# A change to a kernel

A Trainium2 kernel in raw Bass. Each change is traced through the code before it is run; then its result is given, and at the end why.

## The inputs

From the reference program:

~~~python
kernel_name = 'mk_perceiver_d1_seqx_r8_a4fb94'
~~~

The reference program's inputs, by name, type and shape:

~~~text
x: float32 [4, 128, 128]
ctx_1024: float32 [4, 2048, 128]
mask_1x1xSxS2_ff0: float32 [1, 1, 128, 2048]
L0_xattn_Wq: float32 [128, 128]
L0_xattn_bq: float32 [128]
L0_xattn_Wk: float32 [128, 128]
L0_xattn_bk: float32 [128]
L0_xattn_Wv: float32 [128, 128]
L0_xattn_bv: float32 [128]
L0_xattn_Wo: float32 [128, 128]
L0_xattn_bo: float32 [128]
L0_attn_W_in: float32 [128, 128]
L0_attn_W_out: float32 [128, 128]
L0_attn_Wp: float32 [384, 128]
L0_attn_bp: float32 [384]
L0_attn_alpha_log: float32 [128]
L0_attn_delta_bias: float32 [128]
L0_attn_log_gamma: float32 []
L0_ffn_w1: float32 [512, 128]
L0_ffn_b1: float32 [512]
L0_ffn_w2: float32 [128, 512]
L0_ffn_b2: float32 [128]
~~~

## The kernel

This version passes the check below. Parts that the changes do not touch are left out, as marked.

~~~python
import concourse.bass as bass
from concourse import mybir
from contextlib import ExitStack
import math
F32 = mybir.dt.float32
BF16 = mybir.dt.bfloat16
I32 = mybir.dt.int32
ALU = mybir.AluOpType
ACT = mybir.ActivationFunctionType
AX = mybir.AxisListType
P = 128
HEAD_COLS = 9
SQUARINGS = 24
SQ_PERIOD = 3
TINY = 1e-30
LN_EPS = 1e-5
EPS = 1e-12
EPS_A = 1e-4
def perceiver_block(nc, x, ctx_in, mask, Wq, bq, Wk, bk, Wv, bv, Wo, bo, W_in, W_out, Wp, bp,
                    alpha_log, delta_bias, log_gamma, w1, b1, w2, b2, ident_in, gather_in, head_rows_in, out):
    B, T, D = x.shape
    KEYS = ctx_in.shape[1]
    HEADS = 16
    HD = D // HEADS
    PAIRS = HEADS // 2
    CHUNKS = KEYS // 512
    KT = KEYS // P
    HID = w1.shape[0]
    HB = HID // P
    TOK = B * T
    UNITS = PAIRS * CHUNKS
    LEAD = 8
    assert (T, D, CHUNKS, B, HD) == (128, 128, 4, 4, 8)
    K_BLOCKS = (0, 1, 2, 0, 1, 0)
    Q_BLOCKS = (0, 0, 0, 1, 1, 2)
    MAX_ROW = 16 * len(Q_BLOCKS)
    BK, BQ, BV, ALPHA, DBIAS, BP0, B1_0, VECS = 0, 1, 2, 3, 4, 5, 8, 12
    ctx = ExitStack()
    with ctx:
        def sb(name, shape, dt=F32):
            return ctx.enter_context(nc.sbuf_tensor(name, shape, dt))
        sems = {}
        def sem(name):
            sems[name] = ctx.enter_context(nc.semaphore(name))
            return sems[name]
        ident = sb("ident", [P, P])
        ident_bf = sb("ident_bf", [P, P], BF16)
        head_rows = sb("head_rows", [P, 2])
        gather = sb("gather", [P, 2 * HEAD_COLS])
# ... lines 50 to 52 left out
        w_nat = sb("w_nat", [P, 7, D])
# ... lines 54 to 57 left out
        W_IN, W_OUT, W_P, W_Q, W_O = 0, 1, 2, 5, 6
# ... lines 59 to 62 left out
        log_gain = sb("log_gain", [P, 1])
        bo_rows = sb("bo_rows", [P, D])
        b2_rows = sb("b2_rows", [P, D])
# ... lines 66 to 76 left out
        q_rows = sb("q_rows", [P, PAIRS, B, 2, T], BF16)
# ... lines 78 to 91 left out
        rden = sb("rden", [P, 2, 2])
        o_nat = w1_nat
        mask_sb = sb("mask_sb", [P, KEYS])
        select = sb("select", [P, 3, PAIRS, MAX_ROW], BF16)
# ... lines 96 to 99 left out
        power = sb("power", [P, 2, 2, P])
        sq_junk = sb("sq_junk", [P, 2, P])
        fro = sb("fro", [P, 2])
# ... lines 103 to 108 left out
        ps = ctx.enter_context(nc.psum_tensor("ps", [P, 8, 512], F32))
# ... lines 110 to 115 left out
        STATE = q32[:, :]
        ld = {n: sem("ld_" + n) for n in ("ident", "x", "kv", "vec", "ssm", "w", "head_rows", "mlp", "mask", "rows", "gather", "log_gain", "wp")}
# ... lines 118 to 128 left out
        pow_ready = sem("pow_ready")
        fro_ready = sem("fro_ready")
# ... lines 131 to 143 left out
        oT_ready = sem("oT_ready")
        o_turned = sem("o_turned")
        rden_ready = sem("rden_ready")
        o_ready = sem("o_ready")
        stored = sem("stored")
        def once(name):
            return sems[name] if name in sems else sem(name)
        def wait(eng, s, value):
            if isinstance(value, int) and value <= 0:
                return
            eng.wait_ge(s, value)
        def hold(eng, s, value):
            wait(eng, s, value)
            if not isinstance(value, int):
                eng.sem_inc(once("passed_a_hold"))
        def chunk_before(b, c, lag):
            if c >= lag:
                return b, c - lag
            return None if isinstance(b, int) and b == 0 else (b - 1, c - lag + CHUNKS)
        def loop_batches(eng, body):
            body(0)
            with eng.Fori(1, B - 1) as b:
                body(b)
            body(B - 1)
        block = ctx.enter_context(nc.Block())
        @block.sync
        def _(sp):
            def load_ctx(b, c):
                if not isinstance(b, int) or b > 0:
                    wait(sp, ctx_turned, 4 * (b - 1) + c + 1)
                sp.dma_start(ctx_buf[:, c, :, :],
                             ctx_in[bass.ds(b, 1), 512 * c:512 * c + 512, :].rearrange(
                                 "b (p j) d -> p (b j) d", j=4)).then_inc(ctx_loaded[c], 16)
            sp.dma_start(w_kv[:, 0, :], Wk).then_inc(ld["kv"], 16)
            load_ctx(0, 0)
            sp.dma_start(w_kv[:, 1, :], Wv).then_inc(ld["kv"], 16)
            load_ctx(0, 1)
            sp.dma_start(x_sb[:, :, :], x.rearrange("b t d -> t b d")).then_inc(ld["x"], 16)
            load_ctx(0, 2)
            load_ctx(0, 3)
            sp.dma_start(w_nat[:, W_P:W_P + 3, :], Wp.rearrange("(a p) d -> p a d", p=P)).then_inc(ld["wp"], 16)
            sp.dma_start(w1_nat[:, :, :], w1.rearrange("(a p) d -> p a d", p=P)).then_inc(ld["mlp"], 16)
            sp.dma_start(w2_nat[:, :], w2).then_inc(ld["mlp"], 16)
            def load_pair(b, p, blocks=range(len(K_BLOCKS))):
                slot = p % 4
                wait(sp, keyscores_ready, 2 * CHUNKS * (PAIRS * b + p - 3))
                for block in blocks:
                    part = K_BLOCKS[block]
                    sp.dma_start(k_rows[16 * block:16 * block + 16, slot, :],
                                 k_parts[16 * p:16 * p + 16, part, bass.ds(b * KEYS, KEYS)]
                                 ).then_inc(k_rows_loaded[slot], 16)
            for c in range(CHUNKS):
                load_ctx(1, c)
            sp.dma_start(mask_sb[:, :], mask.rearrange("a b q k -> (a b q) k")).then_inc(ld["mask"], 16)
            half = len(K_BLOCKS) // 2
            sp.wait_ge(once("k_pads_ready"), 1)
            for n in range(2 * CHUNKS, B * CHUNKS):
                load_ctx(n // CHUNKS, n % CHUNKS)
                i = n - 2 * CHUNKS
                if i == 0:
                    sp.wait_ge(k3_ready, CHUNKS)
                load_pair(0, i // 2, range(half * (i % 2), half * (i % 2) + half))
            def pairs(b, first=0):
                sp.wait_ge(k3_ready, CHUNKS * b + CHUNKS)
                for p in range(first, PAIRS):
                    load_pair(b, p)
            pairs(0, 4)
            with sp.Fori(1, B) as b:
                pairs(b)
            sp.wait_ge(once("out_ready"), 1)
            sp.dma_start(out.rearrange("b t d -> t b d"), xn[:, :, :]).then_inc(stored, 16)
            sp.wait_ge(stored, 16)
        @block.tensor
        def _(pe):
            pe.wait_ge(ld["ident"], 16)
            def turn(dst, src):
                return pe.transpose(dst, src, ident[:, :])
            pe.wait_ge(ld["kv"], 32)
            for i in range(2):
# ... lines 223 to 226 left out
            def turn_ctx(b, c):
                n = 4 * b + c
                wait(pe, ctxT_ready, n)
                pe.wait_ge(ctx_loaded[c], 16 * b + 16)
                for j in range(4):
                    t = turn(ps[:, 0, P * j:P * j + P], ctx_buf[:, c, j, :])
                t.then_inc(ctx_turned, 1)
            def project_k(b, c):
                n = 4 * b + c
                pe.wait_ge(ctxT_ready, n + 1)
                wait(pe, k1_ready, n - 1)
                wait(pe, r1_ready, n - 1)
                pe.matmul(ps[:, 2 + c % 2, :], kvT[:, 0, :], ctxT[:, c % 2, :], start=True, stop=True
                          ).then_inc(k_done, 1)
            def project_v(b, c):
                wait(pe, v_ready, 4 * b + c - 1)
                for j in range(4):
                    t = pe.matmul(ps[:, 4 + c % 2, P * j:P * j + P], ctxT[:, c % 2, P * j:P * j + P], kvT[:, 1, :],
                                  start=True, stop=True)
                t.then_inc(v_done, 1)
            def square(b, at):
                k, norms = 6 * b + at, 2 * b + at // SQ_PERIOD
                if at % SQ_PERIOD == 0:
                    pe.wait_ge(fro_ready, 2 * norms + 2)
                    pe.matmul(ps[:, 7, 0:2], ones[:, :], fro[:, :], start=True, stop=True
                              ).then_inc(fro_summed, 1)
                pe.wait_ge(pow_ready, k + 1)
                for w in range(2):
                    t = pe.matmul(ps[:, 6, P * w:P * w + P], power[:, at % 2, w, :], power[:, at % 2, w, :],
                                  start=True, stop=True)
                t.then_inc(sq_done, 1)
            def place_q(b, c):
                pair = CHUNKS * (b - 1) + c
                pe.wait_ge(once("q_bank_free"), 2 * pair + 1)
                for part in range(3):
                    t = pe.matmul(ps[0:MAX_ROW, 1, :],
                                  select[:, part, bass.ds(pair, 1), :].rearrange("k p m -> k (p m)"),
                                  q_parts[:, part, :], start=part == 0, stop=part == 2)
                t.then_inc(once("q_placed"), 1)
            def turn_weights(first, n, s):
                for i in range(n):
                    t = turn(ps[:, 1, P * i:P * i + P], w_nat[:, first + i, :])
                t.then_inc(s, 1)
            def prep(b, extra):
                at = 0
                for c in range(CHUNKS):
                    last = chunk_before(b, c, 1)
                    turn_ctx(b, c)
                    square(b, at)
                    at += 1
                    if last:
                        project_k(*last)
                    if c % 2 == 1:
                        square(b, at)
                        at += 1
                    if last:
                        project_v(*last)
                    extra(b, c)
            def extra_first(b, c):
                if c == 0:
                    pe.wait_ge(once("kvT_ready"), 1)
                    pe.wait_ge(ld["wp"], 16)
                    turn_weights(0, 4, once("w_turned"))
                elif c == 1:
                    pe.wait_ge(once("wT_ready"), 1)
                    pe.wait_ge(ld["w"], 32)
                    turn_weights(4, 3, once("w_turned"))
                elif c == 2:
                    pe.wait_ge(once("wT_ready"), 2)
                    pe.wait_ge(once("xn_ready"), B)
                    for i in range(B):
                        t = turn(ps[:, 1, P * i:P * i + P], xn[:, i, :])
                    t.then_inc(once("xn_turned"), 1)
                else:
                    pe.wait_ge(once("xnT_ready"), 1)
                    pe.matmul(ps[:, 1, :], wT[:, W_Q, :], xnT[:, :], start=True, stop=True).then_inc(once("q_done"), 1)
            def extra_last(b, c):
                if c < 2:
# ... lines 305 to 312 left out
                elif c == 2:
                    pe.wait_ge(once("w2T_ready"), 1)
                    pe.wait_ge(once("mask_abs_ready"), 1)
                    turn(ps[0:1, 1, 0:P], mask_abs[:, :]).then_inc(once("mask_turned"), 1)
            pe.wait_ge(ld["ssm"], 32)
            for w in range(2):
                t = pe.matmul(ps[:, 6, P * w:P * w + P], w_nat[:, w, :], w_nat[:, w, :], start=True, stop=True)
# ... lines 320 to 326 left out
            project_k(B - 1, CHUNKS - 1)
            pe.wait_ge(pow_ready, SQUARINGS + 1)
            for w in range(2):
                t = pe.matmul(ps[:, 6, P * w:P * w + P], gram[:, w, :], power[:, 0, w, :], start=True, stop=True)
            t.then_inc(once("ray_done"), 1)
            project_v(B - 1, CHUNKS - 1)
            def mask_query(bank, c):
                pe.matmul(ps[:, bank, :], ident[:, :], mask_sb[:, 512 * c:512 * c + 512].rearrange(
                    "q (p j) -> q j p", j=4), start=True, stop=False)
            def mask_key(dst, c, j, first):
                keys = mask_sb[:, 512 * c:512 * c + 512].rearrange("q (p j) -> q j p", j=4)
                pe.matmul(dst, keys[:, j, :], ident[:, :], start=first, stop=False, skip_group_check=True)
            def scores(b, u, masked):
                p, c = divmod(u, CHUNKS)
                slot = p % 4
                if c == 0:
                    pe.wait_ge(k_rows_loaded[slot], 16 * len(K_BLOCKS) * (2 * b + p // 4 + 1))
                wait(pe, pmax_ready, UNITS * b + u - 1)
                bank = 2 * (u % 2)
                if masked:
# ... lines 347 to 352 left out
            def turn_max(b, p):
                pe.wait_ge(split_step, 4 * (PAIRS * b + p) + 4)
                wait(pe, o_ready, PAIRS * b + p - 1)
                for h in range(2):
                    t = pe.matmul(ps[:, 6 + p % 2, 128 + P * h:128 + P * h + P], max_cols[:, p % 2, h, :],
                                  ident_bf[:, :], start=True, stop=True)
                t.then_inc(max_turned, 1)
            def keyscores(b, u, masked):
# ... lines 361 to 363 left out
                for half in range(2):
                    wait(pe, probs_ready, 2 * (UNITS * b + u) - 1 + half)
                    for j in (2 * half, 2 * half + 1):
                        dst = ps[:, 4 + half, 2 * P * (j % 2):2 * P * (j % 2) + 2 * P]
# ... lines 368 to 375 left out
            def pv(b, u):
                p, c = divmod(u, CHUNKS)
                if c == 0:
                    pe.wait_ge(v_now_ready, PAIRS * b + p + 1)
                    wait(pe, o_ready, PAIRS * b + p - 1)
                    pe.wait_ge(q_max_ready, PAIRS * b + p + 1)
                pe.wait_ge(probs_ready, 2 * (UNITS * b + u) + 2)
# ... lines 383 to 390 left out
            def turn_out(b, p):
                pe.wait_ge(oT_ready, PAIRS * b + p + 1)
                pe.matmul(ps[:, 6 + p % 2, 384:384 + 2 * HEAD_COLS], oT_sb[:, p % 2, :], gather[:, :],
                          start=True, stop=True).then_inc(o_turned, 1)
            def attend(masked):
                for u in range(2):
# ... lines 397 to 436 left out
            pe.wait_ge(once("ident_bf_ready"), 1)
            pe.wait_ge(ld["gather"], 16)
            pe.wait_ge(once("q_pads_ready"), 2)
            any_mask = pe.value_load(mask_flag[0:1, 0:1], min_val=0, max_val=1)
            with pe.If(any_mask > 0):
                attend(True)
            with pe.Else():
                attend(False)
            pe.wait_ge(o_ready, B * PAIRS)
            for b in range(B):
                t = turn(ps[:, 0, P * b:P * b + P], o_nat[:, b, :])
            t.then_inc(once("oN_turned"), 1)
            pe.wait_ge(once("oNT_ready"), 1)
            for b in range(B):
                t = pe.matmul(ps[:, 1, P * b:P * b + P], xnT[:, P * b:P * b + P], wT[:, W_O, :], start=True, stop=True)
            t.then_inc(once("attn_done"), 1)
            pe.wait_ge(once("ln2_ready"), B)
# ... lines 454 to 456 left out
            pe.wait_ge(once("ln2T_ready"), 1)
            for i, bank in ((W_P, 3), (W_P + 1, 4), (W_P + 2, 5), (W_IN, 6)):
                pe.matmul(ps[:, bank, :], wT[:, i, :], xnT[:, :], start=True, stop=True
                          ).then_inc(once("ssm_done"), 1)
            pe.wait_ge(once("yhat_ready"), 1)
            for b in range(B):
                t = pe.matmul(ps[:, 7, P * b:P * b + P], q_r1[:, P * b:P * b + P], wT[:, W_OUT, :],
                              start=True, stop=True)
            t.then_inc(once("y_done"), 1)
# ... lines 466 to 471 left out
                pe.matmul(ps[:, 1 + i, :], w1T[:, i, :], xnT[:, :], start=True, stop=True
                          ).then_inc(once("h_done"), 1)
            for i in range(HB):
                pe.wait_ge(once("gelu_ready"), i + 1)
                for b in range(B):
                    t = pe.matmul(ps[:, 5, P * b:P * b + P], probs[:, i, 0, P * b:P * b + P], w2T[:, i, :],
                                  start=(i == 0 and b == 0), stop=(i == HB - 1), skip_group_check=True)
            t.then_inc(once("mlp_done"), 1)
        @block.scalar
        def _(act):
            act.dma_start(ident[:, :], ident_in).then_inc(ld["ident"], 16)
            rows = lambda v: v.rearrange("(a p) -> a p", p=P)
            for v, at in ((bk, BK), (bq, BQ), (bv, BV), (alpha_log, ALPHA), (delta_bias, DBIAS), (bp, BP0), (b1, B1_0)):
                n = v.shape[0] // P
                act.dma_start(vec_nat[at:at + n, :], rows(v)).then_inc(ld["vec"], 16)
            act.dma_start(w_nat[:, W_IN, :], W_in).then_inc(ld["ssm"], 16)
            act.dma_start(w_nat[:, W_OUT, :], W_out).then_inc(ld["ssm"], 16)
            act.dma_start(w_nat[:, W_Q, :], Wq).then_inc(ld["w"], 16)
            act.dma_start(w_nat[:, W_O, :], Wo).then_inc(ld["w"], 16)
            act.dma_start(head_rows[:, :], head_rows_in).then_inc(ld["head_rows"], 16)
            spread = lambda v: v.rearrange("(a n) -> a n", a=1).broadcast_to((P, D))
            act.dma_start(bo_rows[:, :], spread(bo)).then_inc(ld["rows"], 16)
            act.dma_start(b2_rows[:, :], spread(b2)).then_inc(ld["rows"], 16)
            act.dma_start(log_gain[:, :], log_gamma.broadcast_to((P, 1))).then_inc(ld["log_gain"], 16)
            act.dma_start(gather[:, :], gather_in).then_inc(ld["gather"], 16)
            def copy(dst, src, s, n=1):
                act.activation(dst, src, ACT.Copy).then_inc(s, n)
            act.wait_ge(once("kv_turned"), 1)
            copy(kvT[:, :, :].rearrange("p a d -> p (a d)"), ps[:, 1, 0:2 * P], once("vec_ready"))
            copy(vec[:, :], ps[:, 1, 2 * P:2 * P + VECS], once("kvT_ready"))
            def copy_ctx(b, c):
                n = 4 * b + c
                hold(act, ctx_turned, n + 1)
                hold(act, v_done, n - 1)
                copy(ctxT[:, c % 2, :], ps[:, 0, :], ctxT_ready)
            def first_k(b, c):
                hold(act, k_done, 4 * b + c + 1)
                act.activation(k_parts[:, 0, bass.ds(b * KEYS + 512 * c, 512)], ps[:, 2 + c % 2, :], ACT.Identity,
                               bias=vec[:, BK:BK + 1]).then_inc(k1_ready, 1)
            def second_k(b, c):
                hold(act, r1_ready, 4 * b + c + 1)
                copy(k_parts[:, 1, bass.ds(b * KEYS + 512 * c, 512)], k_r1[:, c % 2, :], k2_ready)
            def take_vall(b, c):
                hold(act, v_done, 4 * b + c + 1)
                dst = v_all[:, bass.ds(b * KT + 4 * c, 4), :].rearrange("p t (h m) -> p (t h) m", m=HEAD_COLS)
                copy(dst[:, :, 0:HD], ps[:, 4 + c % 2, :].rearrange("p (t m) -> p t m", m=HD), v_ready)
            def prep(b, extra):
                for c in range(CHUNKS):
                    copy_ctx(b, c)
                    extra(c)
                    if chunk_before(b, c, 2):
                        take_vall(*chunk_before(b, c, 2))
                    if chunk_before(b, c, 1):
                        first_k(*chunk_before(b, c, 1))
                    if chunk_before(b, c, 2):
                        second_k(*chunk_before(b, c, 2))
            def extra_first(c):
                if c == 1:
                    act.wait_ge(once("w_turned"), 1)
                    copy(wT[:, 0:4, :].rearrange("p a d -> p (a d)"), ps[:, 1, :], once("wT_ready"))
                elif c == 2:
                    act.wait_ge(once("w_turned"), 2)
                    copy(wT[:, 4:7, :].rearrange("p a d -> p (a d)"), ps[:, 1, 0:3 * P], once("wT_ready"))
                elif c == 3:
                    act.wait_ge(once("xn_turned"), 1)
                    copy(xnT[:, :], ps[:, 1, :], once("xnT_ready"))
            def extra_last(c):
                if c == 1:
                    act.wait_ge(once("w_bin_turned"), 1)
                    copy(w1T[:, :, :].rearrange("p a d -> p (a d)"), ps[:, 1, :], once("w1T_ready"))
                elif c == 2:
                    act.wait_ge(once("w_bin_turned"), 2)
                    copy(w2T[:, :, :].rearrange("p a d -> p (a d)"), ps[:, 1, :], once("w2T_ready"))
# ... lines 545 to 552 left out
            second_k(B - 1, CHUNKS - 1)
            act.wait_ge(ld["log_gain"], 16)
            act.activation(sv[:, 0:1], vec[:, ALPHA:ALPHA + 1], ACT.Abs).then_inc(once("alpha_step"), 1)
            act.wait_ge(once("alpha_step"), 1)
            act.activation(sv[:, 1:2], sv[:, 0:1], ACT.Exp, scale=-1.0).then_inc(once("alpha_step"), 1)
            act.wait_ge(once("alpha_step"), 2)
            act.activation(sv[:, 2:3], sv[:, 1:2], ACT.Ln, bias=1.0).then_inc(once("alpha_step"), 1)
            act.activation(sv[:, 3:4], log_gain[:, :], ACT.Exp).then_inc(once("alpha_step"), 1)
            def exp_unit(b, u):
                c = u % CHUNKS
                for h in range(2):
                    hold(act, keyscores_ready, 2 * (UNITS * b + u) + h + 1)
                    if h == 0:
                        hold(act, pv_done, UNITS * b + u - 3)
                    act.activation(probs[:, c, h, :], ps[:, 4 + h, :], ACT.Exp).then_inc(probs_ready, 1)
            def copy_out(b, p):
                hold(act, pv_done, CHUNKS * (PAIRS * b + p) + CHUNKS)
                hold(act, o_turned, PAIRS * b + p - 1)
                copy(oT_sb[:, p % 2, :], ps[:, 6 + p % 2, 0:P], oT_ready)
            def batch(b):
                first = isinstance(b, int) and b == 0
                for u in range(UNITS):
                    exp_unit(b, u)
                    if u % CHUNKS == 0:
                        if u > 0:
                            copy_out(b, u // CHUNKS - 1)
                        elif not first:
                            copy_out(b - 1, PAIRS - 1)
# ... lines 581 to 603 left out
            act.wait_ge(once("lam_ready"), 1)
            act.activation(G_CC, G_P, ACT.Sqrt).then_inc(once("lam_root"), 1)
            act.wait_ge(once("ln3_turned"), 1)
            copy(xnT[:, :], ps[:, 0, :], once("ln3T_ready"))
            for i in range(HB):
                act.wait_ge(once("h_done"), i + 1)
                act.activation(probs[:, i, 0, :], ps[:, 1 + i, :], ACT.Gelu, bias=vec[:, B1_0 + i:B1_0 + i + 1]
                               ).then_inc(once("gelu_ready"), 1)
        @block.gpsimd
        def _(gp):
            gp.memset(ones[:, :], 1.0).then_inc(once("ones_ready"), 1)
            gp.memset(neg_half[:, :], -0.5).then_inc(once("half_ready"), 1)
            def root_inv(name):
                gp.wait_ge(once(name + "_var"), 1)
                gp.tensor_tensor(rstd[:, :], var_eps[:, :], neg_half[:, :], ALU.pow).then_inc(once(name + "_rstd"), 1)
            gp.memset(q_rows[:, :, :, :, :], 0.0
                      ).then_inc(once("q_pads_ready"), 1)
            gp.memset(select[:, :, :, :], 0.0).then_inc(once("select_step"), 1)
            gp.wait_ge(once("half_ready"), 1)
            root_inv("xn")
            gp.wait_ge(ld["ident"], 16)
            gp.wait_ge(once("select_step"), 1)
            for block, part in enumerate(Q_BLOCKS):
                gp.tensor_copy(select[:, part, :, 16 * block:16 * block + 16],
                               ident[:, :].rearrange("k (p r) -> k p r", r=16)).then_inc(once("select_ready"), 1)
            gp.memset(v_all[:, :, :].rearrange("p t (h m) -> p (t h) m", m=HEAD_COLS)[:, :, HD:HD + 1], 1.0
                      ).then_inc(once("v_ones_ready"), 1)
            gp.memset(max_cols[:, :, :, :], 0.0).then_inc(once("q_pads_ready"), 1)
            def third(b, c):
                n = 4 * b + c
                keys = bass.ds(b * KEYS + 512 * c, 512)
                hold(gp, k2_ready, n + 1)
                gp.tensor_tensor(k_parts[:, 2, keys], k_r1[:, c % 2, :], k_parts[:, 1, keys], ALU.subtract
                                 ).then_inc(k3_ready, 1)
            w_halves = ((slice(0, HB), w1_nat[:, :, :].rearrange("p a d -> p (a d)")), (slice(HB, 2 * HB), w2_nat[:, :]))
            flat = lambda t, sl: t[:, sl, :].rearrange("p a d -> p (a d)")
            def binarise(c, half):
                sl, nat = w_halves[half]
# ... lines 642 to 645 left out
                elif c == 1:
                    gp.wait_ge(step, half + 1)
                    gp.wait_ge(once("w_abs_ready"), 2)
                    if half == 0:
                        a = w_abs[:, 0:HB].unsqueeze(2).broadcast_to((P, HB, D))
                    else:
                        a = w_abs[:, HB:HB + 1].unsqueeze(2).broadcast_to((P, HB, D))
                    gp.tensor_tensor(w_bin[:, sl, :], w_sgn[:, sl, :], a, ALU.mult).then_inc(step, 1)
                elif c == 2:
                    gp.wait_ge(step, 2 + half + 1)
                    gp.tensor_tensor(flat(w_bin, sl), flat(w_bin, sl), nat, ALU.subtract).then_inc(step, 1)
                else:
                    gp.wait_ge(step, 4 + half + 1)
                    gp.tensor_tensor(flat(w_bin, sl), flat(w_bin, sl), nat, ALU.add).then_inc(once("w_bin_ready"), 1)
            for c in range(CHUNKS):
                third(0, c)
                if c < 2:
                    for b in range(2 * c, 2 * c + 2):
                        gp.wait_ge(ld["rows"], 32)
                        gp.tensor_tensor(x_bo[:, b, :], x_sb[:, b, :], bo_rows[:, :], ALU.add
                                         ).then_inc(once("x_bo_ready"), 1)
# ... lines 667 to 673 left out
            def take_v(b, p):
                hold(gp, pv_done, CHUNKS * (PAIRS * b + p - 1))
                gp.tensor_copy(v_now[:, p % 2, :, :],
                               v_all[:, bass.ds(b * KT, KT), 2 * HEAD_COLS * p:2 * HEAD_COLS * (p + 1)]
                               ).then_inc(v_now_ready, 1)
# ... lines 679 to 693 left out
            def batch(b):
                for p in range(PAIRS):
                    split_max(b, p)
                    take_v(b, p)
# ... lines 698 to 703 left out
        def _(dve):
            def layernorm(src, name):
# ... lines 706 to 711 left out
                dve.wait_ge(s, 2 * B)
                dve.tensor_scalar(var_eps[:, :], mv[:, :, 1], LN_EPS, None, ALU.add).then_inc(once(name + "_var"), 1)
                dve.wait_ge(once(name + "_rstd"), 1)
                for b in range(B):
                    dve.tensor_scalar(xn[:, b, :], src[:, b, :], mv[:, b, 0:1], rstd[:, b:b + 1],
                                      ALU.subtract, ALU.mult).then_inc(once(name + "_ready"), 1)
            dve.memset(k_rows[:, :, :], 1.0).then_inc(once("k_pads_ready"), 1)
            dve.wait_ge(sq_done, 1)
            dve.tensor_copy(gram[:, :, :], ps[:, 6, 0:2 * P].rearrange("p (w d) -> p w d", w=2)
                            ).then_inc(once("gram_ready"), 1)
            dve.wait_ge(once("gram_ready"), 1)
            dve.tensor_copy(power[:, 0, :, :], gram[:, :, :]).then_inc(pow_ready, 1)
            def split_q():
                dve.wait_ge(once("q_done"), 1)
# ... lines 726 to 737 left out
            def weight_means():
                dve.wait_ge(ld["mlp"], 32)
                dve.tensor_reduce(w_abs[:, 0:HB], w1_nat[:, :, :], AX.X, ALU.add, apply_absolute_value=True
                                  ).then_inc(once("w_abs_step"), 1)
                dve.tensor_reduce(w_abs[:, HB:HB + 1], w2_nat[:, :], AX.X, ALU.add, apply_absolute_value=True
                                  ).then_inc(once("w_abs_step"), 1)
                flat = lambda t, half: t[:, HB * half:HB * half + HB, :].rearrange("p a d -> p (a d)")
                for half, nat in enumerate((w1_nat[:, :, :].rearrange("p a d -> p (a d)"), w2_nat[:, :])):
                    dve.tensor_scalar(flat(w_sgn, half), nat, 0.0, None, ALU.is_gt)
                    dve.tensor_scalar(flat(w_bin, half), nat, 0.0, None, ALU.is_lt).then_inc(once("w_neg_ready"), 1)
                dve.wait_ge(once("w_abs_step"), 2)
                dve.tensor_scalar(w_abs[:, 0:HB], w_abs[:, 0:HB], 1.0 / D, None, ALU.mult
                                  ).then_inc(once("w_abs_ready"), 1)
                dve.tensor_scalar(w_abs[:, HB:HB + 1], w_abs[:, HB:HB + 1], 1.0 / HID, None, ALU.mult
                                  ).then_inc(once("w_abs_ready"), 1)
            def mask_magnitude():
                dve.wait_ge(ld["mask"], 16)
                dve.tensor_reduce(mask_abs[:, :], mask_sb[:, :], AX.X, ALU.max, apply_absolute_value=True
                                  ).then_inc(once("mask_abs_ready"), 1)
            def flag_mask():
                dve.wait_ge(once("mask_turned"), 1)
                dve.tensor_reduce(mask_flag_f[:, :], ps[0:1, 1, 0:P], AX.X, ALU.max).then_inc(once("flag_step"), 1)
                dve.wait_ge(once("flag_step"), 1)
                dve.tensor_scalar(mask_flag[:, :], mask_flag_f[:, :], 0.0, None, ALU.is_gt
                                  ).then_inc(once("mask_flag_ready"), 1)
            def rest_k(b, c):
                n = 4 * b + c
                keys = bass.ds(b * KEYS + 512 * c, 512)
                dve.wait_ge(k1_ready, n + 1)
                wait(dve, k3_ready, n - 1)
                wait(dve, k2_ready, n - 1)
                dve.scalar_tensor_tensor(k_r1[:, c % 2, :], ps[:, 2 + c % 2, :], vec[:, BK:BK + 1],
                                         k_parts[:, 0, keys], ALU.add, ALU.subtract).then_inc(r1_ready, 1)
            def next_power(b, at):
                k, norms = 6 * b + at, 2 * b + at // SQ_PERIOD
                dve.wait_ge(pow_ready, k + 1)
                if at % SQ_PERIOD == 0:
                    for w in range(2):
                        dve.tensor_tensor_reduce(sq_junk[:, w, :], power[:, at % 2, w, :], power[:, at % 2, w, :],
                                                 1.0, 0.0, ALU.mult, ALU.add, fro[:, w:w + 1]).then_inc(fro_ready, 1)
                    dve.wait_ge(fro_summed, norms + 1)
                    dve.tensor_scalar(fro_inv[:, :], ps[:, 7, 0:2], TINY, None, ALU.max).then_inc(fro_inv_ready, 1)
                    dve.wait_ge(fro_inv_ready, 2 * norms + 1)
                    dve.reciprocal(fro_inv[:, :], fro_inv[:, :]).then_inc(fro_inv_ready, 1)
                    dve.wait_ge(fro_inv_ready, 2 * norms + 2)
                    dve.wait_ge(sq_done, k + 2)
                    for w in range(2):
                        t = dve.tensor_scalar(power[:, (at + 1) % 2, w, :], ps[:, 6, P * w:P * w + P],
                                              fro_inv[:, w:w + 1], None, ALU.mult)
                        if w == 0:
                            t.then_inc(once("pow_half"), 1)
                    t.then_inc(pow_ready, 1)
                else:
                    dve.wait_ge(sq_done, k + 2)
                    dve.tensor_copy(power[:, (at + 1) % 2, :, :],
                                    ps[:, 6, 0:2 * P].rearrange("p (w d) -> p w d", w=2)).then_inc(pow_ready, 1)
            def spread_q(b, c):
                pair = CHUNKS * (b - 1) + c
                dve.wait_ge(once("q_placed"), pair + 1)
                for h in range(2):
                    dve.tensor_scalar(q_rows[0:MAX_ROW, bass.ds(pair, 1), :, h, :].rearrange("r p b q -> r (p b) q"),
                                      ps[0:MAX_ROW, 1, :].rearrange("r (b q) -> r b q", b=B),
                                      head_rows[0:MAX_ROW, h:h + 1], None, ALU.mult).then_inc(once("q_bank_free"), 1)
            def prep(b, extra):
                at = 0
                for c in range(CHUNKS):
                    next_power(b, at)
                    at += 1
                    if chunk_before(b, c, 1):
                        rest_k(*chunk_before(b, c, 1))
                    if c % 2 == 1:
                        next_power(b, at)
                        at += 1
                    extra(b, c)
            def extra_first(b, c):
                if c == 0:
                    dve.wait_ge(ld["x"], 16)
                    layernorm(x_sb, "xn")
                elif c == 1:
                    dve.wait_ge(ld["ident"], 16)
                    dve.tensor_copy(ident_bf[:, :], ident[:, :]).then_inc(once("ident_bf_ready"), 1)
                elif c == 2:
                    weight_means()
                else:
                    split_q()
            def extra_last(b, c):
                if c == 1:
                    mask_magnitude()
                elif c == 3:
                    flag_mask()
            dve.wait_ge(ld["head_rows"], 16)
            dve.wait_ge(once("q_pads_ready"), 1)
            prep(0, extra_first)
            with dve.Fori(1, B - 1) as b:
                prep(b, spread_q)
            prep(B - 1, extra_last)
            rest_k(B - 1, CHUNKS - 1)
            dve.wait_ge(once("ray_done"), 1)
            for w in range(2):
                dve.tensor_tensor_reduce(sq_junk[:, w, :], ps[:, 6, P * w:P * w + P], power[:, 0, w, :],
                                         1.0, 0.0, ALU.mult, ALU.add, ray[:, w:w + 1]).then_inc(once("ray_ready"), 1)
            dve.wait_ge(once("ray_ready"), 2)
            for w in range(2):
                dve.tensor_tensor_reduce(sq_junk[:, w, :], power[:, 0, w, :], power[:, 0, w, :],
                                         1.0, 0.0, ALU.mult, ALU.add, ray[:, 2 + w:3 + w]
                                         ).then_inc(once("ray_ready"), 1)
            dve.wait_ge(once("ray_summed"), 1)
            dve.tensor_scalar(ray_all[:, :], ps[:, 7, 0:4], TINY, None, ALU.max).then_inc(once("ray_all_ready"), 1)
            dve.wait_ge(once("ray_all_ready"), 1)
            dve.reciprocal(fro_inv[:, :], ray_all[:, 2:4]).then_inc(once("ray_inv"), 1)
            dve.wait_ge(once("ray_inv"), 1)
            dve.tensor_tensor(norm_inv[:, :], ray_all[:, 0:2], fro_inv[:, :], ALU.mult).then_inc(once("norm_step"), 1)
            dve.wait_ge(once("norm_step"), 1)
            dve.tensor_scalar(norm_inv[:, :], norm_inv[:, :], 1.0, None, ALU.max).then_inc(once("norm_step"), 1)
            for i in range(2):
                dve.memset(ps[:, 6 + i, 0:P], 0.0).then_inc(once("out_banks_zeroed"), 1)
            def max_unit(b, u):
                p, c = divmod(u, CHUNKS)
                dve.wait_ge(scores_ready, UNITS * b + u + 1)
                if c == 0:
                    wait(dve, negmax_ready, PAIRS * b + p - 1)
                bank = 2 * (u % 2)
                dve.tensor_reduce(pmax[:, p % 2, :, c], ps[:, bank:bank + 2, :], AX.X, ALU.max
                                  ).then_inc(pmax_ready, 1)
            def neg_max(b, p):
                i = PAIRS * b + p
                dve.wait_ge(pmax_ready, CHUNKS * i + CHUNKS)
                wait(dve, split_step, 4 * (i - 1))
                dve.tensor_reduce(negmax[:, p % 2, :], pmax[:, p % 2, :, :], AX.X, ALU.max, negate=True
                                  ).then_inc(negmax_ready, 1)
            def add_max(b, p):
                dve.wait_ge(max_turned, PAIRS * b + p + 1)
                wait(dve, keyscores_ready, 2 * CHUNKS * (PAIRS * b + p - 1))
                dve.tensor_tensor(q_max[:, p % 2, :, :],
                                  ps[:, 6 + p % 2, 128:384].rearrange("r (h q) -> r h q", h=2),
                                  q_rows[:, p, bass.ds(b, 1), :, :].rearrange("r b h q -> r (b h) q"), ALU.add).then_inc(q_max_ready, 1)
            def normalise(b, p):
                i = PAIRS * b + p
                o = ps[:, 6 + p % 2, 384:384 + 2 * HEAD_COLS].rearrange("q (h m) -> q h m", h=2)
                dve.wait_ge(o_turned, i + 1)
                wait(dve, o_ready, i - 1)
                dve.reciprocal(rden[:, p % 2, :], o[:, :, HD]).then_inc(rden_ready, 1)
                dve.wait_ge(rden_ready, i + 1)
                dve.tensor_tensor(o_nat[:, bass.ds(b, 1), 16 * p:16 * p + 16].rearrange("q b (h m) -> q (b h) m", h=2),
                                  o[:, :, 0:HD], rden[:, p % 2, :].unsqueeze(2).broadcast_to((P, 2, HD)), ALU.mult
                                  ).then_inc(o_ready, 1)
            def before(b, p, lag):
                if p >= lag:
                    return b, p - lag
                if isinstance(b, int) and b == 0:
                    return None
                return b - 1, p - lag + PAIRS
            def batch(b):
                for u in range(UNITS):
                    p, c = divmod(u, CHUNKS)
                    max_unit(b, u)
                    if c == CHUNKS - 1:
                        neg_max(b, p)
                    if c == 0 and before(b, p, 3):
                        normalise(*before(b, p, 3))
                    if c == 1 and before(b, p, 1):
                        add_max(*before(b, p, 1))
            loop_batches(dve, batch)
            normalise(B - 1, PAIRS - 3)
            add_max(B - 1, PAIRS - 1)
            normalise(B - 1, PAIRS - 2)
            normalise(B - 1, PAIRS - 1)
            tail = once("tail_step")
            steps = [0]
            def step(t, wait_for=True):
                t.then_inc(tail, 1)
                steps[0] += 1
                if wait_for:
                    dve.wait_ge(tail, steps[0])
            dve.tensor_scalar(sv[:, 6:7], vec[:, ALPHA:ALPHA + 1], 0.0, sv[:, 2:3], ALU.max, ALU.add
                              ).then_inc(once("small_step"), 1)
            dve.wait_ge(once("small_step"), 1)
            dve.tensor_scalar(sv[:, 4:5], sv[:, 6:7], -1.0, None, ALU.mult).then_inc(once("small_ready"), 1)
            dve.tensor_tensor(sv[:, 5:6], vec[:, BP0:BP0 + 1], vec[:, DBIAS:DBIAS + 1], ALU.add
                              ).then_inc(once("small_ready"), 1)
            dve.wait_ge(once("norm_ready"), 1)
            step(dve.tensor_tensor(sv[:, 7:8], sv[:, 3:4], norm_inv[:, 0:1], ALU.mult))
            flat_bd = lambda t: t[:, :, :].rearrange("p b d -> p (b d)")
            dve.wait_ge(once("attn_done"), 1)
            dve.wait_ge(once("x_bo_ready"), B)
            step(dve.tensor_tensor(flat_bd(x_sb), ps[:, 1, :], flat_bd(x_bo), ALU.add))
            layernorm(x_sb, "ln2")
            dve.wait_ge(once("ssm_done"), 4)
            dve.wait_ge(once("sp_step"), 3)
            step(dve.tensor_scalar(DELTA, ps[:, 3, :], sv[:, 5:6], 0.0, ALU.add, ALU.max))
            dve.tensor_tensor(DELTA, DELTA, SP_LN, ALU.add).then_inc(once("delta_ready"), 1)
            step(dve.tensor_scalar(U_S, ps[:, 6, :], sv[:, 7:8], None, ALU.mult))
            dve.wait_ge(once("tanh_ready"), 2)
            step(dve.tensor_tensor(U_S, U_S, G_B, ALU.mult))
            dve.wait_ge(once("a0_ready"), 1)
            step(dve.tensor_scalar(G_A, G_A0, 1.0 - EPS_A, None, ALU.min))
            step(dve.tensor_tensor(G_Q, G_A, G_B, ALU.mult), False)
            step(dve.tensor_tensor(G_P, G_A, G_A, ALU.mult))
            dve.wait_ge(once("cc_ready"), 1)
            step(dve.tensor_tensor(G_P, G_P, G_CC, ALU.add))
            dve.wait_ge(once("r_ready"), 1)
            step(dve.tensor_tensor(G_D, G_P, G_R, ALU.subtract), False)
            step(dve.tensor_tensor(G_P, G_P, G_R, ALU.add))
            step(dve.tensor_tensor(G_D, G_D, G_D, ALU.mult), False)
            step(dve.scalar_tensor_tensor(G_Q, G_Q, 4.0, G_Q, ALU.mult, ALU.mult))
            dve.scalar_tensor_tensor(G_D, G_D, EPS, G_Q, ALU.add, ALU.add).then_inc(once("disc_ready"), 1)
            dve.wait_ge(once("disc_root"), 1)
            step(dve.tensor_tensor(G_P, G_P, G_D, ALU.add))
            step(dve.tensor_scalar(G_P, G_P, 0.5, EPS, ALU.mult, ALU.add))
            dve.tensor_scalar(G_P, G_P, 1.0, None, ALU.max).then_inc(once("lam_ready"), 1)
# ... lines 948 to 957 left out
            dve.tensor_tensor(by_t(q_r1[:, :])[:, :, 1:T], by_t(G_CS)[:, :, 1:T], by_t(STATE)[:, :, 0:T - 1],
                              ALU.mult).then_inc(once("yhat_ready"), 1)
            dve.wait_ge(once("y_done"), 1)
            step(dve.scalar_tensor_tensor(flat_bd(x_sb), ps[:, 7, :], norm_inv[:, 1:2], flat_bd(x_sb),
# ... lines 962 to 966 left out
            dve.wait_ge(once("ln3_turned"), 1)
            dve.tensor_tensor(flat_bd(xn), ps[:, 5, :], flat_bd(x_bo), ALU.add).then_inc(once("out_ready"), 1)
_INS = ['x', 'ctx_1024', 'mask_1x1xSxS2_ff0', 'L0_xattn_Wq', 'L0_xattn_bq', 'L0_xattn_Wk', 'L0_xattn_bk',
        'L0_xattn_Wv', 'L0_xattn_bv', 'L0_xattn_Wo', 'L0_xattn_bo', 'L0_attn_W_in', 'L0_attn_W_out', 'L0_attn_Wp',
        'L0_attn_bp', 'L0_attn_alpha_log', 'L0_attn_delta_bias', 'L0_attn_log_gamma', 'L0_ffn_w1', 'L0_ffn_b1',
        'L0_ffn_w2', 'L0_ffn_b2']
def kernel(**inputs):
# ... lines 974 to 977 left out
    gather = _np.zeros((P, 2 * HEAD_COLS), _np.float32)
# ... lines 979 to 981 left out
    head_rows = (_np.arange(P)[:, None] // 8 % 2 == _np.arange(2)[None, :]).astype(_np.float32)
# ... lines 983 to 985 left out
    for name in _INS + list(consts):
# ... lines 987 to 990 left out
        args.append(nc.dram_tensor(f"in_{name}_dram", a.shape, _mybir.dt.from_np(a.dtype),
                                   kind="ExternalInput").ap())
    args.append(nc.dram_tensor("out_0_dram", (4, 128, 128), _mybir.dt.float32, kind="ExternalOutput").ap())
# ... lines 994 to 997 left out
~~~

## The check

Each version is built for the chip and then run in the instruction-level simulator with its race detector on. The run must end, and the outputs must be finite and agree with the reference within bounds. A version can fail by a data race, a semaphore race, a deadlock, NaN or inf, wrong values, a read of memory that it has not written, or a refusal by the build. The simulator fills memory that was never written with NaN and refuses most reads of bytes that still belong to an earlier tile.

## Change 1, to the kernel above

~~~diff
--- before.py
+++ after.py
@@ -177,11 +177,16 @@
             sp.dma_start(w_kv[:, 0, :], Wk).then_inc(ld["kv"], 16)
             load_ctx(0, 0)
             sp.dma_start(w_kv[:, 1, :], Wv).then_inc(ld["kv"], 16)
+            sp.dma_start(w_nat[:, W_IN, :], W_in).then_inc(ld["ssm"], 16)
+            sp.dma_start(w_nat[:, W_OUT, :], W_out).then_inc(ld["ssm"], 16)
             load_ctx(0, 1)
             sp.dma_start(x_sb[:, :, :], x.rearrange("b t d -> t b d")).then_inc(ld["x"], 16)
             load_ctx(0, 2)
             load_ctx(0, 3)
             sp.dma_start(w_nat[:, W_P:W_P + 3, :], Wp.rearrange("(a p) d -> p a d", p=P)).then_inc(ld["wp"], 16)
+            sp.dma_start(w_nat[:, W_Q, :], Wq).then_inc(ld["w"], 16)
+            sp.dma_start(w_nat[:, W_O, :], Wo).then_inc(ld["w"], 16)
+            load_ctx(1, 0)
             sp.dma_start(w1_nat[:, :, :], w1.rearrange("(a p) d -> p a d", p=P)).then_inc(ld["mlp"], 16)
             sp.dma_start(w2_nat[:, :], w2).then_inc(ld["mlp"], 16)
             def load_pair(b, p, blocks=range(len(K_BLOCKS))):
@@ -192,7 +197,7 @@
                     sp.dma_start(k_rows[16 * block:16 * block + 16, slot, :],
                                  k_parts[16 * p:16 * p + 16, part, bass.ds(b * KEYS, KEYS)]
                                  ).then_inc(k_rows_loaded[slot], 16)
-            for c in range(CHUNKS):
+            for c in range(1, CHUNKS):
                 load_ctx(1, c)
             sp.dma_start(mask_sb[:, :], mask.rearrange("a b q k -> (a b q) k")).then_inc(ld["mask"], 16)
             half = len(K_BLOCKS) // 2
@@ -484,16 +489,6 @@
             for v, at in ((bk, BK), (bq, BQ), (bv, BV), (alpha_log, ALPHA), (delta_bias, DBIAS), (bp, BP0), (b1, B1_0)):
                 n = v.shape[0] // P
                 act.dma_start(vec_nat[at:at + n, :], rows(v)).then_inc(ld["vec"], 16)
-            act.dma_start(w_nat[:, W_IN, :], W_in).then_inc(ld["ssm"], 16)
-            act.dma_start(w_nat[:, W_OUT, :], W_out).then_inc(ld["ssm"], 16)
-            act.dma_start(w_nat[:, W_Q, :], Wq).then_inc(ld["w"], 16)
-            act.dma_start(w_nat[:, W_O, :], Wo).then_inc(ld["w"], 16)
-            act.dma_start(head_rows[:, :], head_rows_in).then_inc(ld["head_rows"], 16)
-            spread = lambda v: v.rearrange("(a n) -> a n", a=1).broadcast_to((P, D))
-            act.dma_start(bo_rows[:, :], spread(bo)).then_inc(ld["rows"], 16)
-            act.dma_start(b2_rows[:, :], spread(b2)).then_inc(ld["rows"], 16)
-            act.dma_start(log_gain[:, :], log_gamma.broadcast_to((P, 1))).then_inc(ld["log_gain"], 16)
-            act.dma_start(gather[:, :], gather_in).then_inc(ld["gather"], 16)
             def copy(dst, src, s, n=1):
                 act.activation(dst, src, ACT.Copy).then_inc(s, n)
             act.wait_ge(once("kv_turned"), 1)
@@ -616,9 +611,15 @@
             def root_inv(name):
                 gp.wait_ge(once(name + "_var"), 1)
                 gp.tensor_tensor(rstd[:, :], var_eps[:, :], neg_half[:, :], ALU.pow).then_inc(once(name + "_rstd"), 1)
-            gp.memset(q_rows[:, :, :, :, :], 0.0
+            gp.dma_start(head_rows[:, :], head_rows_in).then_inc(ld["head_rows"], 16)
+            spread = lambda v: v.rearrange("(a n) -> a n", a=1).broadcast_to((P, D))
+            gp.dma_start(bo_rows[:, :], spread(bo)).then_inc(ld["rows"], 16)
+            gp.dma_start(b2_rows[:, :], spread(b2)).then_inc(ld["rows"], 16)
+            gp.dma_start(log_gain[:, :], log_gamma.broadcast_to((P, 1))).then_inc(ld["log_gain"], 16)
+            gp.dma_start(gather[:, :], gather_in).then_inc(ld["gather"], 16)
+            gp.memset(q_rows[:, :, :, :, :].rearrange("r p b h q -> r (p b h q)").bitcast(F32), 0.0
                       ).then_inc(once("q_pads_ready"), 1)
-            gp.memset(select[:, :, :, :], 0.0).then_inc(once("select_step"), 1)
+            gp.memset(select[:, :, :, :].rearrange("k s p m -> k (s p m)").bitcast(F32), 0.0).then_inc(once("select_step"), 1)
             gp.wait_ge(once("half_ready"), 1)
             root_inv("xn")
             gp.wait_ge(ld["ident"], 16)
@@ -768,13 +769,14 @@
                 wait(dve, k2_ready, n - 1)
                 dve.scalar_tensor_tensor(k_r1[:, c % 2, :], ps[:, 2 + c % 2, :], vec[:, BK:BK + 1],
                                          k_parts[:, 0, keys], ALU.add, ALU.subtract).then_inc(r1_ready, 1)
+            def sum_squares(slot):
+                for w in range(2):
+                    dve.tensor_tensor_reduce(sq_junk[:, w, :], power[:, slot, w, :], power[:, slot, w, :],
+                                             1.0, 0.0, ALU.mult, ALU.add, fro[:, w:w + 1]).then_inc(fro_ready, 1)
             def next_power(b, at):
                 k, norms = 6 * b + at, 2 * b + at // SQ_PERIOD
                 dve.wait_ge(pow_ready, k + 1)
                 if at % SQ_PERIOD == 0:
-                    for w in range(2):
-                        dve.tensor_tensor_reduce(sq_junk[:, w, :], power[:, at % 2, w, :], power[:, at % 2, w, :],
-                                                 1.0, 0.0, ALU.mult, ALU.add, fro[:, w:w + 1]).then_inc(fro_ready, 1)
                     dve.wait_ge(fro_summed, norms + 1)
                     dve.tensor_scalar(fro_inv[:, :], ps[:, 7, 0:2], TINY, None, ALU.max).then_inc(fro_inv_ready, 1)
                     dve.wait_ge(fro_inv_ready, 2 * norms + 1)
@@ -791,6 +793,9 @@
                     dve.wait_ge(sq_done, k + 2)
                     dve.tensor_copy(power[:, (at + 1) % 2, :, :],
                                     ps[:, 6, 0:2 * P].rearrange("p (w d) -> p w d", w=2)).then_inc(pow_ready, 1)
+                if (at + 1) % SQ_PERIOD == 0:
+                    dve.wait_ge(pow_ready, k + 2)
+                    sum_squares((at + 1) % 2)
             def spread_q(b, c):
                 pair = CHUNKS * (b - 1) + c
                 dve.wait_ge(once("q_placed"), pair + 1)
@@ -803,11 +808,11 @@
                 for c in range(CHUNKS):
                     next_power(b, at)
                     at += 1
-                    if chunk_before(b, c, 1):
-                        rest_k(*chunk_before(b, c, 1))
                     if c % 2 == 1:
                         next_power(b, at)
                         at += 1
+                    if chunk_before(b, c, 1):
+                        rest_k(*chunk_before(b, c, 1))
                     extra(b, c)
             def extra_first(b, c):
                 if c == 0:
@@ -825,6 +830,8 @@
                     mask_magnitude()
                 elif c == 3:
                     flag_mask()
+            dve.wait_ge(pow_ready, 1)
+            sum_squares(0)
             dve.wait_ge(ld["head_rows"], 16)
             dve.wait_ge(once("q_pads_ready"), 1)
             prep(0, extra_first)
@@ -871,12 +878,14 @@
                 dve.tensor_tensor(q_max[:, p % 2, :, :],
                                   ps[:, 6 + p % 2, 128:384].rearrange("r (h q) -> r h q", h=2),
                                   q_rows[:, p, bass.ds(b, 1), :, :].rearrange("r b h q -> r (b h) q"), ALU.add).then_inc(q_max_ready, 1)
+            def out_of(p):
+                return ps[:, 6 + p % 2, 384:384 + 2 * HEAD_COLS].rearrange("q (h m) -> q h m", h=2)
+            def invert(b, p):
+                dve.wait_ge(o_turned, PAIRS * b + p + 1)
+                wait(dve, o_ready, PAIRS * b + p - 1)
+                dve.reciprocal(rden[:, p % 2, :], out_of(p)[:, :, HD]).then_inc(rden_ready, 1)
             def normalise(b, p):
-                i = PAIRS * b + p
-                o = ps[:, 6 + p % 2, 384:384 + 2 * HEAD_COLS].rearrange("q (h m) -> q h m", h=2)
-                dve.wait_ge(o_turned, i + 1)
-                wait(dve, o_ready, i - 1)
-                dve.reciprocal(rden[:, p % 2, :], o[:, :, HD]).then_inc(rden_ready, 1)
+                i, o = PAIRS * b + p, out_of(p)
                 dve.wait_ge(rden_ready, i + 1)
                 dve.tensor_tensor(o_nat[:, bass.ds(b, 1), 16 * p:16 * p + 16].rearrange("q b (h m) -> q (b h) m", h=2),
                                   o[:, :, 0:HD], rden[:, p % 2, :].unsqueeze(2).broadcast_to((P, 2, HD)), ALU.mult
@@ -891,17 +900,21 @@
                 for u in range(UNITS):
                     p, c = divmod(u, CHUNKS)
                     max_unit(b, u)
-                    if c == CHUNKS - 1:
-                        neg_max(b, p)
+                    if c == 0 and before(b, p, 1):
+                        neg_max(*before(b, p, 1))
                     if c == 0 and before(b, p, 3):
+                        invert(*before(b, p, 3))
+                    if c == 1 and before(b, p, 3):
                         normalise(*before(b, p, 3))
                     if c == 1 and before(b, p, 1):
                         add_max(*before(b, p, 1))
             loop_batches(dve, batch)
-            normalise(B - 1, PAIRS - 3)
-            add_max(B - 1, PAIRS - 1)
-            normalise(B - 1, PAIRS - 2)
-            normalise(B - 1, PAIRS - 1)
+            neg_max(B - 1, PAIRS - 1)
+            for p in range(PAIRS - 3, PAIRS):
+                invert(B - 1, p)
+                if p == PAIRS - 3:
+                    add_max(B - 1, PAIRS - 1)
+                normalise(B - 1, p)
             tail = once("tail_step")
             steps = [0]
             def step(t, wait_for=True):
~~~

### Trace

1. Hunks in order.
 - SP issues W_in and W_out after Wv (`ld["ssm"]`), Wq and Wo after Wp (`ld["w"]`), then `load_ctx(1, 0)`, all ahead of the MLP loads. The later loop becomes `range(1, CHUNKS)`.
 - ACT loses nine DMAs.
 - gpsimd gains five of them (`head_rows`, `rows` twice, `log_gain`, `gather`), and its memsets of `q_rows` and `select` use flattened F32 views.
 - DVE: `sum_squares` is split out of `next_power`, primed once, and issued after the powers of at=2 and at=5.
 - DVE `prep`: `rest_k` moves behind the second `next_power`.
 - DVE attention: `normalise` is split into `invert` and `normalise`. `neg_max` moves from c=3 to c=0 of the next pair, and `normalise` from c=0 to c=1.
 - DVE drain: `neg_max`, then a loop with `invert`, `add_max` on its first trip, and `normalise`.

2. DMA moves: does each semaphore still reach its count? `ssm` gets two increments of 16 against `pe.wait_ge(ld["ssm"], 32)`, `w` two against 32, and `rows` two against 32. The others get 16. All nine removed transfers reappear, and each full count still means that all of its data landed.

3. Can `load_ctx(1, 0)` on SP block something PE needs first? It waits `ctx_turned` >= 1, produced by `turn_ctx(0, 0)`. PE first needs ident, kv, vec and ssm. kv and ssm precede it on SP, and ident and vec are on ACT. `ctx_loaded[0]` has its first 16 from the earlier load. The second load starts only after the first chunk was turned, so the count of 16 cannot be met by mixed increments. Nothing cycles here.

4. Memsets through F32: `q_rows` has 8*4*2*128 = 8192 bf16 per partition and `select` has 3*8*96 = 2304, both even. Zero is the same bit pattern in both dtypes. Same bytes, same semaphores.

5. `sum_squares`: do the counts fit? Priming gives `fro_ready` 2. `square(0, 0)` waits 2*0+2 = 2. After at=2, `pow_ready` >= 4 is waited for, slot (2+1)%2 = 1 is summed, and `fro_ready` becomes 4. `square(0, 3)` has norms=1 and waits 4. After at=5, slot 0 is summed, giving 6, and `square(1, 0)` has norms=2 and waits 6. At the end at=5 of batch 3 adds an unused 2.
 Is `fro` overwritten while PE reads it? The next overwrite follows `dve.wait_ge(fro_summed, norms + 1)` in an earlier `next_power` on the same queue, so PE has finished reading.

6. `prep` order: at c=1 of batch 0 DVE now runs `next_power(0,1)`, `next_power(0,2)`, `rest_k(0,0)`. The second needs `sq_done` >= 4 from PE's `square(0,2)`, which follows `project_k(0,0)`. That waits `ctxT_ready` 1 and `r1_ready` n-1 = -1, which is skipped.
 At a middle trip, b=1 c=3: `project_k` of n=6 waits `r1_ready` >= 5, that is `rest_k` of n=0..4. DVE has passed n=5 at c=2. No cycle.

7. `neg_max` at c=0 of pair p handles p-1. Does `max_unit` overwrite its `pmax` slot first? `max_unit` of pair p writes slot p%2, while `neg_max` reads (p-1)%2. The guard `wait(dve, negmax_ready, PAIRS * b + p - 1)` asks for `neg_max` up to p-2, issued at pair p-1. For b=0, p=1 the value is 0. For batch b, p=0 the value is 8b-1, met by `neg_max` of (b-1, 6) issued at pair 7. Closed.

8. Steady state of `normalise`: `turn_max(q)` on PE waits `o_ready` >= q-1, so `normalise(q-2)` must be complete. DVE now issues that at unit 4q+5, after `max_unit` 4q+5, where it used to be at 4q+4. Whether PE issues scores 4q+5 before `turn_max(q)` depends on `attend`, which is partly left out; no verdict rests on it. At c=1 `normalise(p-3)` precedes `add_max(p-1)`, which is the order that `turn_max(p-1)` needs.

9. The drain: is that same order kept? The loop ends with `normalise` last issued for (3, 4) at pair 7 c=1, i=28. So `o_ready` can be at most 29.
 Then `neg_max(3, 7)` is issued. The for loop has p=5: `invert(3, 5)` waits `o_turned` >= 30 and `o_ready` >= 28, and increments only `rden_ready`.
 Since `p == PAIRS - 3`, `add_max(3, 7)` comes next, with `dve.wait_ge(max_turned, PAIRS * b + p + 1)` = 24+7+1 = 32. Only after it is `normalise(3, 5)` issued, which would bring `o_ready` to 30.

10. Who raises `max_turned` to 32? `turn_max` does so once per call, and the call for (3, 7) is the 32nd. It begins with `wait(pe, split_step, ...)`-style gating on 4*31+4 = 128, then `wait(pe, o_ready, PAIRS * b + p - 1)` = 30.
 `o_ready` is incremented only at the end of `normalise`, once each, and is 29 here. The missing one is `normalise(3, 5)`, i=29, which is behind `add_max(3, 7)` on the same in-order DVE queue. So DVE waits for `max_turned` 32, PE waits for `o_ready` 30, and neither can advance.
 The old drain had `normalise(B - 1, PAIRS - 3)` before `add_max(B - 1, PAIRS - 1)`, which supplied 30 in time.

11. Correction to step 10: the first wait of `turn_max` is a plain `pe.wait_ge(split_step, ...)`. This does not alter the cycle. Could the hidden parts of `attend` avoid it? The wait is inside `turn_max` itself, and the key scores of the last pair need its `q_max`. No PE ordering produces `max_turned` 32 without `o_ready` 30.

12. Weighing: the loads, the memsets, the norm sums and the `pmax` reuse close. The drain cycle is independent of timing and of the mask branch. The possible steady-state cycle of step 8 would show as the same kind of failure. The forecast is a hang: at the latest at the end of attention DVE stops in `add_max(3, 7)` and PE in `turn_max(3, 7)`.

Verdict before the run: it deadlocks (chance of passing: 3 in 100).

### Result

The version deadlocked.

~~~text
DeadlockException: Deadlock detected!
simulate(): machine quiescent with 42 timeline(s) still parked — deadlock:
  core 0 I-391: parked on SemWait { wait: SyncWait { sync_type: semaphore, id: 151, ant_name: Some("out_ready"), wait_mode: sem_ge_imm, wait_value: Some(1), wait_reg: None }, receive_overhead_ns: 0 }
  core 0 I-6629: parked on SemWait { wait: SyncWait { sync_type: semaphore, id: 148, ant_name: Some("o_ready"), wait_mode: sem_ge_imm, wait_value: Some(30), wait_reg: None }, receive_overhead_ns: 29 }
  core 0 I-7999: parked on SemWait { wait: SyncWait { sync_type: semaphore, id: 142, ant_name: Some("keyscores_ready"), wait_mode: sem_ge_imm, wait_value: Some(247), wait_reg: None }, receive_overhead_ns: 4 }
[cut]
~~~

## Trying a fix

Steps 9 and 10 found it. I-6629, parked on `o_ready` at 30, fits `turn_max(3, 7)`; `keyscores_ready` 247 fits the `exp_unit` hold for its first key scores, 2*(96+27)+1. The printed message is cut before any DVE line. `normalise(3, 5)` must precede `add_max(3, 7)` in the drain.

~~~diff
--- before.py
+++ after.py
@@ -913,7 +913,7 @@
             for p in range(PAIRS - 3, PAIRS):
                 invert(B - 1, p)
+                normalise(B - 1, p)
                 if p == PAIRS - 3:
                     add_max(B - 1, PAIRS - 1)
-                normalise(B - 1, p)
             tail = once("tail_step")
             steps = [0]
~~~

With `normalise(3, 5)` issued before `add_max(3, 7)`, `o_ready` reaches 30 and `turn_max(3, 7)` can raise `max_turned` to 32. `invert(3, 5)` needs only `o_turned` 30 and `o_ready` 28, as before the change. The waits reached pair 31, so the steady-state order seems to close. The remaining risk is a race the hang hid, in the moved loads or the split `invert`; every reuse traced so far is guarded, so a pass is likely. Chance of passing: 90 in 100.

The patched version passed the check.

The run confirms the order: the drain ends and the outputs agree (the patched version was not run on a chip). The patch cures the fault and gives up only the `add_max` between `invert(3, 5)` and `normalise(3, 5)`; the rest of the change stays. The try's "its first key scores" is false of `turn_max(3, 7)`: 27 is the last unit of pair 6, and pair 7 starts at 28, which would give 249.

## Why change 1 failed

The deciding rule: a wait on an in-order engine must be met by increments queued ahead of it there, or by other engines whose own waits need nothing queued behind it. It follows from the code's waits plus the strict FIFO that the Trainium skill's TensorE page gives for VectorE. Before the change, `normalise(B - 1, PAIRS - 3)` ahead of `add_max(B - 1, PAIRS - 1)` protected the drain. A chip would hang too (not run).

The trace in hindsight. The forecast was right, by the real cause. Steps 9 and 10 decided it and hold; step 10's wording of the `split_step` wait was put right in step 11.

Step 8 left a doubt about the steady state that rests on the left-out part of `attend`. The patched version keeps the same loop order and ends, so the simulator does not deadlock there. Step 11's claim that the last pair's key scores need `q_max` rests on left-out lines of `keyscores`, but the cycle does not need it.

To carry over. When a pipelined step is split in two and the drain after the loop is rewritten, compare the drain's order with the loop's: for each semaphore wait there, count the increments already queued ahead of it on the same in-order engine, following the wait through the other engine's own guards.
